# A change to a kernel

A Trainium2 kernel in raw Bass. Each change is traced through the code before it is run; then its result is given, and at the end why.

## The inputs

The reference program's inputs, by name, type and shape:

~~~text
x: float32 [1, 2048, 256]
ctx_1024: float32 [1, 1601, 256]
mask_BxSxS2_ik0: int32 [1, 2048, 1601]
g_xattn: float32 [2]
g_ffn: float32 [2]
L0_xattn_wq: float32 [256, 256]
L0_xattn_bq: float32 [256]
L0_xattn_wk: float32 [256, 256]
L0_xattn_bk: float32 [256]
L0_xattn_wv: float32 [256, 256]
L0_xattn_bv: float32 [256]
L0_xattn_wo: float32 [256, 256]
L0_xattn_bo: float32 [256]
L0_ffn_w1s: float32 [256, 1024]
L0_ffn_w2s: float32 [256, 1024]
L0_ffn_w3s: float32 [1024, 256]
L0_ffn_W1: float32 [8, 256, 1024]
L0_ffn_W2: float32 [8, 256, 1024]
L0_ffn_W3: float32 [8, 1024, 256]
L0_ffn_Wg: float32 [256, 8]
L1_xattn_wq: float32 [256, 256]
L1_xattn_bq: float32 [256]
L1_xattn_wk: float32 [256, 256]
L1_xattn_bk: float32 [256]
L1_xattn_wv: float32 [256, 256]
L1_xattn_bv: float32 [256]
L1_xattn_wo: float32 [256, 256]
L1_xattn_bo: float32 [256]
L1_ffn_W_gate_router: float32 [256, 8]
L1_ffn_expert_bias: float32 [8]
L1_ffn_Wg: float32 [8, 256, 192]
L1_ffn_Wu: float32 [8, 256, 192]
L1_ffn_Wd: float32 [8, 192, 256]
L1_ffn_Wg_s: float32 [256, 192]
L1_ffn_Wu_s: float32 [256, 192]
L1_ffn_Wd_s: float32 [192, 256]
~~~

## The kernel

This version passes the check below. Parts that the changes do not touch are left out, as marked.

~~~python
from contextlib import ExitStack
import concourse.bass as bass
from concourse import mybir
F32 = mybir.dt.float32
BF16 = mybir.dt.bfloat16
I32 = mybir.dt.int32
ALU = mybir.AluOpType
ACT = mybir.ActivationFunctionType
AX = mybir.AxisListType
P = 128
T = 2048
D = 256
S = 1601
H = 16
DK = D // H
DB = D // P
QT = T // P
KT = -(-S // P)
CH = 512
NC = T // CH
HALF = 1024
PART = 3
ROWS = 6 * DK
AUG = ROWS + PART
PIECES = [(0, 401), (401, 400), (801, 400), (1201, 400)]
VW = 32
NEG = -float(2 ** 100)
WINDOW = CH
E = 8
RING = 3
assert sum(n for _, n in PIECES) == S
def keys_of(kt):
    return min(P, S - kt * P)
def wait(eng, sem, value, apart=False):
# ... lines 35 to 41 left out
class Scope:
    used = []
    def __init__(self, nc, ctx, stage):
        self.nc, self.ctx, self.stage = nc, ctx, stage
    def sb(self, name, shape, dt):
        return self.ctx.enter_context(self.nc.sbuf_tensor(f"{self.stage}_{name}", shape, dt))
    def ps(self, name, shape, dt):
        return self.ctx.enter_context(self.nc.psum_tensor(f"{self.stage}_{name}", shape, dt))
    def sem(self, name):
        made = self.ctx.enter_context(self.nc.semaphore(f"{self.stage}_{name}"))
        Scope.used.append(made.num)
        return made
def clear_semaphores(nc):
# ... lines 55 to 62 left out
    with nc.Block() as block:
        @block.gpsimd
        def _(pool):
            for first, end in runs:
                pool.sem_clear(range(first, end))
def make_constants(nc, io, const):
    with ExitStack() as ctx:
        sc = Scope(nc, ctx, "const")
        filled, made, gates_in, gated = sc.sem("filled"), sc.sem("made"), sc.sem("gates_in"), sc.sem("gated")
        raw = sc.sb("raw_gates", [P, 4], F32)
        block = ctx.enter_context(nc.Block())
        @block.gpsimd
        def _(pool):
            pool.memset(const["ident"][:, :], 0.0).then_inc(filled, 1)
            pool.memset(const["ident_bf"][:, :], 0.0).then_inc(filled, 1)
            for n, m in enumerate((const["ident"], const["ident_bf"])):
                pool.wait_ge(filled, n + 1)
# ... lines 80 to 90 stand in the diff
        def _(sp):
            for n, g in enumerate(("g_xattn", "g_ffn")):
                sp.dma_start(raw[:, 2 * n:2 * n + 2],
                             io[g].rearrange("(a n) -> a n", a=1).broadcast_to([P, 2])).then_inc(gates_in, 16)
        @block.scalar
# ... lines 96 to 108 stand in the diff
        c_t = sc.sb("c_t", [P, DB, S], F32)
        wk_t = sc.sb("wk_t", [P, 2, DB, D], F32)
        wv_t = sc.sb("wv_t", [P, DB, 2, D], F32)
        bv = sc.sb("bv", [P, 2, D], F32)
# ... lines 113 to 164 stand in the diff
                    for eb in range(DB):
# ... lines 166 to 244 stand in the diff
    dve.tensor_tensor(rest, full, parts[0], ALU.subtract).then_inc(split, 1)
    dve.wait_ge(split, base + 2)
    dve.tensor_copy(parts[1], rest).then_inc(split, 1)
    dve.wait_ge(split, base + 3)
    dve.tensor_tensor(rest, rest, parts[1], ALU.subtract).then_inc(split, 1)
    dve.wait_ge(split, base + 4)
    dve.tensor_copy(parts[2], rest).then_inc(split, 1)
class Keys:
    def __init__(self, first, size, pieces, late, maxima_at):
        self.first, self.S, self.pieces = first, size, pieces
        self.KT = -(-size // P)
# ... lines 256 to 258 left out
        self.sums_at = min(late + 2, self.KT - 1)
        assert sum(n for _, n in pieces) == size and self.KT % RING == 1
    def keys_of(self, kt):
# ... lines 262 to 329 stand in the diff
        KT = keys.KT
        FIRST = min(8, KT)
        turn = [sc.ps(f"turn{n}", [P, 2 * FIRST * P], BF16) for n in range(2)]
        cut, turned, copied = sc.sem("cut"), sc.sem("turned"), sc.sem("copied")
        block = ctx.enter_context(nc.Block())
        kl = keys.keys_of(KT - 1)
# ... lines 336 to 338 left out
        def _(dve):
            if not whole:
                for t in range(QT):
                    dve.tensor_copy(mask_q[:, t], mask_all[:, t, keys.slice(0, keys.S)]).then_inc(cut, 1)
        @block.tensor
        def _(pe):
            for t in range(QT):
                if not whole:
                    pe.wait_ge(cut, t + 1)
                if t >= 2:
                    pe.wait_ge(copied, len(runs) * (t - 1))
                for kt in range(KT):
                    kn = keys.keys_of(kt)
                    last = pe.transpose(turn[t % 2][0:kn, kt * P:(kt + 1) * P], mask_q[:, t, kt * P:kt * P + kn],
                                        const["ident_bf"][:, :])
                last.then_inc(turned, 1)
        @block.scalar
        def _(act):
            for t in range(QT):
                act.wait_ge(turned, t + 1)
                src = turn[t % 2][:, :].rearrange("p (k q) -> p k q", q=P)
                for p, a, b in runs:
                    act.activation(mask_k[0:p, a:b, t * P:(t + 1) * P], src[0:p, a:b], ACT.Copy).then_inc(copied, 1)
def normalise(nc, const, stage, src, x_nt, x_n):
    with ExitStack() as ctx:
        sc = Scope(nc, ctx, stage)
        LD = 4
# ... lines 366 to 371 left out
        bank = [sc.ps(f"bank{n}", [P, CH], F32) for n in range(4)]
        landed = [sc.sem(f"landed{n}") for n in range(LD)]
        counted, spread, stable, rooted, inverted = (sc.sem(n) for n in ("counted", "spread", "stable", "rooted", "inverted"))
        scaled, turned = sc.sem("scaled"), sc.sem("turned")
        copied = [sc.sem("copied_dve"), sc.sem("copied_act")]
        block = ctx.enter_context(nc.Block())
        x_tiles = src.rearrange("(t p) d -> p t d", p=P)
        per = QT // LD
        @block.sync
        def _(sp):
            for n in range(LD):
                sp.dma_start(x_in[:, n * per:(n + 1) * per], x_tiles[:, n * per:(n + 1) * per]).then_inc(landed[n], 16)
# ... lines 384 to 407 left out
        def _(act):
            act.wait_ge(stable, 1)
            act.activation(std[:, :], var[:, :], ACT.Sqrt).then_inc(rooted, 1)
            for n in range(1, QT // 2, 2):
                copy_out(n, lambda o, i: act.activation(o, i, ACT.Copy), act)
        @block.tensor
        def _(pe):
            for n in range(QT // 2):
                if n >= 4:
                    pe.wait_ge(copied[n % 2], (n - 4) // 2 + 1)
                for t in (2 * n, 2 * n + 1):
                    pe.wait_ge(scaled, t + 1)
                    for b in range(DB):
# ... lines 421 to 437 stand in the diff
                if n >= 4:
                    pe.wait_ge(added, n - 3)
                for db in range(DB):
# ... lines 441 to 463 stand in the diff
    tail_rows = S - (KT - 1) * P
    with ExitStack() as ctx:
        sc = Scope(nc, ctx, f"attend{l}_{KT}")
        k_st = sc.sb("k_st", [AUG, RING, S], BF16)
        q_st = sc.sb("q_st", [AUG, RING, T], BF16)
# ... lines 469 to 472 left out
        junk = sc.sb("junk", [P, RING, PIECES[0][1]], BF16)
        m_rest = sc.sb("m_rest", [QT, P], F32)
        m_part = sc.sb("m_part", [QT, RING, PART, P], BF16)
        o_sb = sc.sb("o_sb", [P, CH], F32)
        inv_sum = sc.sb("inv_sum", [P, RING, NC, NC], F32)
        s_bank = [sc.ps(f"s_bank{n}", [P, HALF], F32) for n in range(2)]
        p_bank = [sc.ps(f"p_bank{n}", [P, CH], F32) for n in range(RING)]
# ... lines 480 to 485 stand in the diff
        entry_ready = sc.sem("entry_ready")
        entry_done = sc.sem("entry_done")
        max_ready = sc.sem("max_ready")
# ... lines 489 to 495 left out
        block = ctx.enter_context(nc.Block())
        LOADS = 9
# ... lines 498 to 540 left out
        def _(sp):
            def load(h, slot):
                ch = bass.ds(h * DK, DK)
                for g, n in GROUPS_K:
                    sp.dma_start(k_st[g * DK:(g + n) * DK, slot], scratch["k"][l, 0:n, ch, keys.slice(0, S)]).then_inc(stack_in[slot], 16)
                for g, n in GROUPS_Q:
                    sp.dma_start(q_st[g * DK:(g + 1) * DK, slot], scratch["q"][n, ch, :]).then_inc(stack_in[slot], 16)
            load(0, 0)
            for kt in range(KT):
                if kt == KT - 1 and tail_rows < P:
# ... lines 551 to 556 stand in the diff
                    prev = (slot - 1) % RING
                    for n in range(PART):
                        sp.dma_start(q_st[ROWS + n:ROWS + n + 1, prev].rearrange("a (t q) -> a t q", q=P),
# ... lines 560 to 566 left out
            for i in range(4):
                body(i, i % RING, True, i >= 2, i >= 1)
            with sp.Fori(4, H - RING, RING) as j:
                for u in range(RING):
# ... lines 571 to 576 stand in the diff
                pool.memset(values[:, KT - 1], 0.0).then_inc(tail_zero, 1)
                pool.wait_ge(tail_zero, 1)
            pool.memset(k_st[ROWS:AUG, :, :], 1.0).then_inc(fixed, 1)
# ... lines 580 to 590 left out
        def _(pe):
            pe.wait_ge(fixed, 3)
            def entry(i, slot, what, n):
                wait(pe, entry_done, entries_before(i) + (n - RING + 1))
                bank = bank_of(i, n)
# ... lines 596 to 603 left out
                else:
                    t, c = divmod(what, NP)
                    k0, kn = PIECES[c]
# ... lines 607 to 609 left out
            def scores(h, hs, kt, half):
                kn = keys_of(kt)
# ... lines 612 to 679 left out
        def _(dve):
# ... lines 681 to 691 left out
            def split_max(i, prev, n):
                wait(dve, entry_ready, entries_before(i) + (n + 1))
                turned = bank_of(i, n)[0:QT, 0:P]
# ... lines 695 to 703 left out
            def norm(i, slot, n):
# ... lines 705 to 709 left out
                dve.tensor_tensor(out, sums[:, :, :, 0:DK], inv_sum[:, slot].unsqueeze(3).to_broadcast([P, NC, NC, DK]),
                                  ALU.mult).then_inc(entry_done, 1)
            def body(i, slot, mx, tail, fresh):
# ... lines 713 to 721 left out
                if mx:
                    wait(dve, entry_done, entries_before(i) + many)
                    dve.tensor_reduce(row_max[:, slot, :], piece_max[:, slot], AX.X, ALU.max).then_inc(max_ready, 1)
            iterations(dve, body)
# ... lines 726 to 756 stand in the diff
        x_in = sc.sb("x_in", [P, QT, D], F32)
        a_t = sc.sb("a_t", [P, DB, T], F32)
        biased = sc.sb("biased", [P, 2, D], F32)
# ... lines 760 to 763 left out
        landed, marked, turned = sc.sem("landed"), sc.sem("marked"), sc.sem("turned")
        copied = sc.sem("copied")
        ready, with_bias, added, stored = sc.sem("ready"), sc.sem("with_bias"), sc.sem("added"), sc.sem("stored")
        block = ctx.enter_context(nc.Block())
        last_head = (H - 1) % RING
        @block.sync
        def _(sp):
            sp.dma_start(x_in[:, :, :], x_src.rearrange("(t p) d -> p t d", p=P)).then_inc(landed, 16)
            for n in range(4):
                sp.wait_ge(added, 4 * (n + 1))
                sp.dma_start(x_dst.rearrange("(t p) d -> p t d", p=P)[:, 4 * n:4 * n + 4],
                             x_out[:, 4 * n:4 * n + 4]).then_inc(stored, 16)
            sp.wait_ge(stored, 64)
# ... lines 777 to 799 left out
        def _(act):
            for n in range(QT // 2):
                act.wait_ge(turned, n + 1)
                act.activation(a_t[:, :, 2 * n * P:2 * (n + 1) * P].rearrange("p b (t q) -> p t b q", t=2),
                               t_bank[n % 4][:, :].rearrange("p (t b q) -> p t b q", t=2, b=DB), ACT.Copy)\
                    .then_inc(copied, 1)
# ... lines 806 to 839 left out
def route_and_share(nc, io, const, scratch, m, x_nt, x_n, acc, place, weight, slot_expert, resident=None):
    l, F, FW, FT, NS, K = m.l, m.F, m.FW, m.FT, m.NS, m.K
    with ExitStack() as ctx:
        sc = Scope(nc, ctx, f"share{l}")
# ... lines 844 to 846 left out
        bias = sc.sb("bias", [P, E], F32)
# ... lines 848 to 854 left out
        total = sc.sb("total", [P, QT, E], F32)
        count = sc.sb("count", [P, E], F32)
        over = sc.sb("over", [P, E, QT], F32)
        slots = sc.sb("slots", [P, E], F32)
        ends = sc.sb("ends", [P, 2, E], F32)
        start = sc.sb("start", [P, E], F32)
        row = sc.sb("row", [P, QT, E], F32)
# ... lines 862 to 872 left out
        router_in, w_in = sc.sem("router_in"), sc.sem("w_in")
# ... lines 874 to 880 left out
        block = ctx.enter_context(nc.Block())
        tiles = [(c, f) for c in range(NC) for f in range(FT)]
# ... lines 883 to 900 left out
        def _(pool):
            pool.wait_ge(placed, K)
            for k in range(K):
                for t in range(QT):
                    pool.indirect_dma_start(scratch["sorted"][l][:, :],
                                            bass.IndirectOffsetOnAxis(ap=place[:, k, t:t + 1], axis=0),
                                            x_n[:, t], None).then_inc(scattered, 16)
            pool.wait_ge(scattered, 16 * K * QT)
# ... lines 909 to 943 left out
        def _(act):
            act.wait_ge(logits_ready, 1)
            act.activation(scores[:, :, :], r_bank[:, :, :], ACT.Copy if l == 0 else ACT.Sigmoid).then_inc(logits_act, 1)
            for n, (c, f) in enumerate(tiles):
                act.wait_ge(gate_up[0], n + 1)
                if n >= 2:
                    act.wait_ge(hid_ready, n - 1)
                act.activation(g_act[:, n % 2], a_bank[n % 2][0:FW, :], m.func).then_inc(activated, 1)
# ... lines 952 to 1043 left out
        sc = Scope(nc, ctx, f"slots{l}")
        w_up = sc.sb("w_up", [P, 2, 2, DB, F], F32)
        w_dn = sc.sb("w_dn", [FW, 2, FT, D], F32)
        rows = sc.sb("rows", [P, 2, D], F32)
# ... lines 1048 to 1067 left out
        block = ctx.enter_context(nc.Block())
        assert NS % 2 == 1
        first = lambda s, n=1: isinstance(s, int) and s < n
# ... lines 1071 to 1249 left out
        sc = Scope(nc, ctx, f"slots{l}")
        rows = sc.sb("rows", [P, NS, D], F32)
# ... lines 1252 to 1263 left out
        block = ctx.enter_context(nc.Block())
# ... lines 1265 to 1279 left out
            tiles = scratch["sorted"][l].rearrange("(t p) d -> p t d", p=P)
# ... lines 1281 to 1390 left out
def collect(nc, const, scratch, m, acc, place, weight, x_src, x_dst):
    l, K = m.l, m.K
    with ExitStack() as ctx:
        sc = Scope(nc, ctx, f"collect{l}")
        back = sc.sb("back", [P, K, QT, D], F32)
        x_in = sc.sb("x_in", [P, QT, D], F32)
        x_landed, summed, final, stored = sc.sem("x_landed"), sc.sem("summed"), sc.sem("final"), sc.sem("stored")
        gathered = const["gathered"][l]
        block = ctx.enter_context(nc.Block())
        @block.gpsimd
        def _(pool):
            for t in range(QT):
                for k in range(K):
                    pool.indirect_dma_start(back[:, k, t], None, scratch["back"][l][:, :],
                                            bass.IndirectOffsetOnAxis(ap=place[:, k, t:t + 1], axis=0))\
                        .then_inc(gathered[t], 16)
            for t in range(QT):
                pool.wait_ge(gathered[t], 16 * K)
        @block.sync
        def _(sp):
            sp.dma_start(x_in[:, :, :], x_src.rearrange("(t p) d -> p t d", p=P)).then_inc(x_landed, 16)
            for n in range(4):
                sp.wait_ge(final, 4 * (n + 1))
                sp.dma_start(x_dst.rearrange("(t p) d -> p t d", p=P)[:, 4 * n:4 * n + 4],
                             acc[:, 4 * n:4 * n + 4]).then_inc(stored, 16)
            sp.wait_ge(stored, 64)
        @block.vector
        def _(dve):
            dve.wait_ge(x_landed, 16)
            for t in range(QT):
# ... lines 1421 to 1428 left out
                dve.scalar_tensor_tensor(out=acc[:, t], in0=acc[:, t], scalar=const["gates"][:, 2 + l:3 + l],
                                         in1=x_in[:, t], op0=ALU.mult, op1=ALU.add).then_inc(final, 1)
def flamingo_kernel(nc, io, out):
    Scope.used.clear()
    scratch = {
        "k": nc.dram_tensor("k_parts", [2, PART, D, S], BF16, kind="Internal").ap(),
        "q": nc.dram_tensor("q_parts", [PART, D, T], BF16, kind="Internal").ap(),
        "v": nc.dram_tensor("v_rows", [2, S, D], F32, kind="Internal").ap(),
        "sorted": [nc.dram_tensor(f"sorted{l}", [Moe(l).NS * P, D], F32, kind="Internal").ap() for l in range(2)],
        "back": [nc.dram_tensor(f"back{l}", [Moe(l).NS * P, D], F32, kind="Internal").ap() for l in range(2)],
    }
    x_mid = [nc.dram_tensor(f"x_mid{n}", [T, D], F32, kind="Internal").ap() for n in range(3)]
    x_of = [io["x"][0]] + x_mid + [out[0]]
    with ExitStack() as ctx:
        sc = Scope(nc, ctx, "keep")
# ... lines 1444 to 1450 stand in the diff
            "gates": sc.sb("gates", [P, 4], F32),
            "wq_t": sc.sb("wq_t", [P, 2, DB, D], F32), "wo_t": sc.sb("wo_t", [P, 2, DB, D], F32),
            "bqk": sc.sb("bqk", [P, 4 * DB], F32),
# ... lines 1454 to 1475 stand in the diff
            with ExitStack() as part:
                keep = Scope(nc, part, f"keep_f{l}")
                m = Moe(l)
                acc = keep.sb("acc", [P, QT, D], F32)
                place, weight = keep.sb("place", [P, m.K, QT], I32), keep.sb("weight", [P, m.K, QT], F32)
# ... lines 1481 to 1485 left out
                with ExitStack() as rows:
                    keep_x = Scope(nc, rows, f"keep_x{l}")
                    x_nt, x_n = keep_x.sb("x_nt", [P, DB, T], F32), keep_x.sb("x_n", [P, QT, D], F32)
# ... lines 1489 to 1500 left out
def kernel(**inputs):
# ... lines 1502 to 1506 left out
    arrays, io = {}, {}
# ... lines 1508 to 1510 left out
        io[name] = nc.dram_tensor(f"in_{name}_dram", a.shape, _mybir.dt.from_np(a.dtype), kind="ExternalInput").ap()
    (shape, dtype), = _OUTS
# ... lines 1513 to 1516 left out
~~~

## The check

Each version is built for the chip and then run in the instruction-level simulator with its race detector on. The run must end, and the outputs must be finite and agree with the reference within bounds. A version can fail by a data race, a semaphore race, a deadlock, NaN or inf, wrong values, a read of memory that it has not written, or a refusal by the build. The simulator fills memory that was never written with NaN and refuses most reads of bytes that still belong to an earlier tile.

## Change 1, to the kernel above

~~~diff
--- before.py
+++ after.py
@@ -80,11 +80,12 @@
                 pool.affine_select(out=m[:, :], in_=m[:, :], compare_op=ALU.not_equal, fill=1.0, base=0,
                                    pattern=[[-1, P]], channel_multiplier=1).then_inc(made, 1)
             pool.memset(const["ones"][:, :], 1.0).then_inc(filled, 1)
+            pool.memset(const["zeros"][:, :], 0.0).then_inc(made, 1)
             pool.memset(const["earlier"][:, :], 1.0).then_inc(filled, 1)
             pool.wait_ge(filled, 4)
             pool.affine_select(out=const["earlier"][:, :], in_=const["earlier"][:, :], compare_op=ALU.is_gt, fill=0.0,
                                base=0, pattern=[[1, P]], channel_multiplier=-1).then_inc(made, 1)
-            pool.wait_ge(made, 3)
+            pool.wait_ge(made, 4)
             for n in range(const["number"].shape[1]):
                 pool.memset(const["number"][:, n:n + 1], float(n)).then_inc(made, 1)
         @block.sync
@@ -96,13 +97,12 @@
         def _(act):
             act.wait_ge(gates_in, 32)
             act.activation(const["gates"][:, :], raw[:, :], ACT.Tanh).then_inc(gated, 1)
-def prepare_context(nc, io, const, scratch):
+def prepare_context(nc, io, const, scratch, mask_q, unseen):
     with ExitStack() as ctx:
         sc = Scope(nc, ctx, "ctx")
-        names = [f"L{l}_xattn_w{w}" for l in range(2) for w in "qkvo"]
-        NW = len(names)
-        ZR = 4
-        zeros = sc.sb("zeros", [P, ZR, D], F32)
+        order = "vkqo"
+        names = [f"L{l}_xattn_w{w}" for w in order for l in range(2)]
+        NW, LOADS, VR = len(names), 4, 4
         w_nat = sc.sb("w_nat", [P, NW, DB, D], F32)
         b_nat = sc.sb("b_nat", [2 * DB * 2, P], F32)
         c_nat = sc.sb("c_nat", [P, KT, D], F32)
@@ -113,52 +113,67 @@
         k_full = sc.sb("k_full", [P, DB, S], F32)
         k_rest = sc.sb("k_rest", [P, DB, S], F32)
         k_part = sc.sb("k_part", [P, PART, DB, S], BF16)
-        v_out = sc.sb("v_out", [P, KT, 2, D], F32)
-        bank = [sc.ps(f"bank{n}", [P, CH], F32) for n in range(8)]
-        w_in, b_in, c_in, bv_in = sc.sem("w_in"), sc.sem("b_in"), sc.sem("c_in"), sc.sem("bv_in")
+        v_out = sc.sb("v_out", [P, VR, 2, D], F32)
+        raw = sc.sb("raw", [P, 2, S], I32)
+        tile_sum = sc.sb("tile_sum", [P, S], BF16)
+        ones = sc.sb("ones", [P, 1], BF16)
+        bank = [sc.ps(f"bank{n}", [P, CH], F32) for n in range(4)]
+        w_in = [sc.sem(f"w_in_{w}") for w in order]
+        b_in, bv_in = sc.sem("b_in"), sc.sem("bv_in")
+        c_in = [sc.sem(f"c_in{n}") for n in range(LOADS)]
         turned, copied = sc.sem("turned"), sc.sem("copied")
+        b_turned, b_copied = sc.sem("b_turned"), sc.sem("b_copied")
         c_turned, c_copied = sc.sem("c_turned"), sc.sem("c_copied")
         k_ready, k_copied = sc.sem("k_ready"), sc.sem("k_copied")
         v_ready, v_added = sc.sem("v_ready"), sc.sem("v_added")
-        split, stored = sc.sem("split"), sc.sem("stored")
-        zeroed, cleared = sc.sem("zeroed"), sc.sem("cleared")
+        v_stored = [sc.sem(f"v_stored{n}") for n in range(VR)]
+        split = sc.sem("split")
+        k_stored = [sc.sem(f"k_stored{b}") for b in range(DB)]
+        landed = [sc.sem("landed0"), sc.sem("landed1")]
+        made, merged, one_made = sc.sem("made"), sc.sem("merged"), sc.sem("one_made")
         block = ctx.enter_context(nc.Block())
-        KCH = PIECES
+        units = [(l, b) for l in range(2) for b in range(DB)]
+        chunks = [(l, b, c) for l, b in units for c in range(len(PIECES))]
+        per = -(-(KT - 1) // LOADS)
         @block.gpsimd
         def _(pool):
-            pool.memset(zeros[:, :, :], 0.0).then_inc(zeroed, 1)
+            pool.memset(ones[:, :], 1.0).then_inc(one_made, 1)
+            pool.wait_ge(made, 1)
+            pool.tensor_copy(tile_sum[:, :], mask_q[:, 0]).then_inc(merged, 1)
+            for t in range(1, QT):
+                pool.wait_ge(made, t + 1)
+                pool.wait_ge(merged, t)
+                pool.tensor_tensor(tile_sum[:, :], tile_sum[:, :], mask_q[:, t], ALU.add).then_inc(merged, 1)
         @block.sync
         def _(sp):
+            def load_mask(t):
+                if t >= 2:
+                    sp.wait_ge(made, t - 1)
+                sp.dma_start(raw[:, t % 2], io["mask_BxSxS2_ik0"][0, t * P:(t + 1) * P, :]).then_inc(landed[t % 2], 16)
             for n, name in enumerate(names):
-                sp.dma_start(w_nat[:, n], io[name].rearrange("(b p) d -> p b d", p=P)).then_inc(w_in, 16)
-            for n, name in enumerate(["L0_xattn_bq", "L0_xattn_bk", "L1_xattn_bq", "L1_xattn_bk"]):
-                sp.dma_start(b_nat[DB * n:DB * n + DB, :], io[name].rearrange("(b p) -> b p", p=P)).then_inc(b_in, 16)
-            sp.wait_ge(zeroed, 1)
-            clears = 0
-            for rows in scratch["sorted"]:
-                tiles = rows.rearrange("(t p) d -> p t d", p=P)
-                for t in range(0, tiles.shape[1], ZR):
-                    n = min(ZR, tiles.shape[1] - t)
-                    sp.dma_start(tiles[:, t:t + n], zeros[:, 0:n]).then_inc(cleared, 16)
-                    clears += 1
-            for l in range(2):
+                sp.dma_start(w_nat[:, n], io[name].rearrange("(b p) d -> p b d", p=P)).then_inc(w_in[n // 2], 16)
+                if n == 3:
+                    load_mask(0)
+                    load_mask(1)
+            for kt in range(KT):
+                kn = keys_of(kt)
+                sp.wait_ge(v_added, kt + 1)
+                sp.dma_start(scratch["v"][:, kt * P:kt * P + kn, :].rearrange("l p d -> p l d"), v_out[0:kn, kt % VR])\
+                    .then_inc(v_stored[kt % VR], 16)
+                load_mask(kt + 2)
+            load_mask(QT - 1)
+            for n, (l, b) in enumerate(units):
                 for part in range(PART):
-                    sp.wait_ge(split, 5 * l + (1, 3, 5)[part])
-                    for b in range(DB):
-                        sp.dma_start(scratch["k"][l, part, b * P:(b + 1) * P, :], k_part[:, part, b]).then_inc(stored, 16)
-            sp.wait_ge(v_added, KT)
-            for l in range(2):
-                sp.dma_start(scratch["v"][l, 0:(KT - 1) * P, :].rearrange("(t p) d -> p t d", p=P),
-                             v_out[:, 0:KT - 1, l]).then_inc(stored, 16)
-                sp.dma_start(scratch["v"][l, (KT - 1) * P:S, :], v_out[0:keys_of(KT - 1), KT - 1, l]).then_inc(stored, 16)
-            sp.wait_ge(stored, 16 * (2 * PART * DB + 4))
-            sp.wait_ge(cleared, 16 * clears)
-        def k_tiles():
-            return [(l, b, c) for l in range(2) for b in range(DB) for c in range(len(KCH))]
+                    sp.wait_ge(split, 5 * n + (1, 3, 5)[part])
+                    sp.dma_start(scratch["k"][l, part, b * P:(b + 1) * P, :], k_part[:, part, b]).then_inc(k_stored[b], 16)
+            for n in range(VR):
+                sp.wait_ge(v_stored[n], 16 * len(range(n, KT, VR)))
+            for b in range(DB):
+                sp.wait_ge(k_stored[b], 16 * 2 * PART)
         @block.tensor
         def _(pe):
-            pe.wait_ge(w_in, 16 * NW)
-            for n in range(NW):
+            def turn_weight(n):
+                pe.wait_ge(w_in[n // 2], 32)
                 if n >= 2:
                     pe.wait_ge(copied, n - 1)
                 for db in range(DB):
@@ -166,79 +181,106 @@
                         last = pe.transpose(bank[n % 2][:, db * D + eb * P:db * D + (eb + 1) * P],
                                             w_nat[:, n, eb, db * P:(db + 1) * P], const["ident"][:, :])
                 last.then_inc(turned, 1)
-            pe.wait_ge(b_in, 64)
-            last = pe.transpose(bank[2][:, 0:4 * DB], b_nat[:, :], const["ident"][0:4 * DB, 0:4 * DB]).then_inc(turned, 1)
-            pe.wait_ge(c_in, 32)
             for kt in range(KT):
+                pe.wait_ge(c_in[kt // per if kt < KT - 1 else LOADS - 1], 16 if kt < KT - 1 else 32)
                 if kt >= 2:
                     pe.wait_ge(c_copied, kt - 1)
                 kn = keys_of(kt)
                 for db in range(DB):
-                    last = pe.transpose(bank[4 + kt % 2][:, db * P:db * P + kn], c_nat[0:kn, kt, db * P:(db + 1) * P],
+                    last = pe.transpose(bank[2 + kt % 2][:, db * P:db * P + kn], c_nat[0:kn, kt, db * P:(db + 1) * P],
                                         const["ident"][0:kn, 0:kn])
                 last.then_inc(c_turned, 1)
-            pe.wait_ge(copied, NW + 1)
+            pe.wait_ge(b_in, 64)
+            pe.transpose(unseen[:, 0:4 * DB], b_nat[:, :], const["ident"][0:4 * DB, 0:4 * DB]).then_inc(b_turned, 1)
+            for n in range(4):
+                turn_weight(n)
+            pe.wait_ge(copied, 2)
             pe.wait_ge(c_copied, KT)
-            for n, (l, b, c) in enumerate(k_tiles()):
-                if n >= 2:
-                    pe.wait_ge(k_copied, n - 1)
-                k0, kn = KCH[c]
-                for db in range(DB):
-                    last = pe.matmul(bank[n % 2][:, 0:kn], wk_t[:, l, db, b * P:(b + 1) * P], c_t[:, db, k0:k0 + kn],
-                                     start=(db == 0), stop=(db == DB - 1))
-                last.then_inc(k_ready, 1)
             for kt in range(KT):
                 if kt >= 2:
                     pe.wait_ge(v_added, kt - 1)
                 kn = keys_of(kt)
                 for db in range(DB):
-                    last = pe.matmul(bank[6 + kt % 2][0:kn, :], c_t[:, db, kt * P:kt * P + kn],
+                    last = pe.matmul(bank[2 + kt % 2][0:kn, :], c_t[:, db, kt * P:kt * P + kn],
                                      wv_t[:, db].rearrange("p l d -> p (l d)"), start=(db == 0), stop=(db == DB - 1))
                 last.then_inc(v_ready, 1)
+            pe.wait_ge(copied, 4)
+            for n, (l, b, c) in enumerate(chunks):
+                if n >= 2:
+                    pe.wait_ge(k_copied, n - 1)
+                k0, kn = PIECES[c]
+                for db in range(DB):
+                    last = pe.matmul(bank[n % 2][:, 0:kn], wk_t[:, l, db, b * P:(b + 1) * P], c_t[:, db, k0:k0 + kn],
+                                     start=(db == 0), stop=(db == DB - 1))
+                last.then_inc(k_ready, 1)
+            pe.wait_ge(k_copied, len(chunks))
+            for n in range(4, NW):
+                turn_weight(n)
+            pe.wait_ge(one_made, 1)
+            pe.wait_ge(b_copied, 1)
+            pe.wait_ge(merged, QT)
+            for k0 in range(0, S, CH):
+                kn = min(CH, S - k0)
+                pe.matmul(unseen[0:1, k0:k0 + kn], ones[:, :], tile_sum[:, k0:k0 + kn], start=True, stop=True)
         @block.scalar
         def _(act):
-            act.dma_start(c_nat[:, 0:KT - 1], io["ctx_1024"][0, 0:(KT - 1) * P, :].rearrange("(t p) d -> p t d", p=P))\
-                .then_inc(c_in, 16)
-            act.dma_start(c_nat[0:keys_of(KT - 1), KT - 1], io["ctx_1024"][0, (KT - 1) * P:S, :]).then_inc(c_in, 16)
+            for n in range(LOADS):
+                a, b = n * per, min((n + 1) * per, KT - 1)
+                act.dma_start(c_nat[:, a:b], io["ctx_1024"][0, a * P:b * P, :].rearrange("(t p) d -> p t d", p=P))\
+                    .then_inc(c_in[n], 16)
+            act.dma_start(c_nat[0:keys_of(KT - 1), KT - 1], io["ctx_1024"][0, (KT - 1) * P:S, :])\
+                .then_inc(c_in[LOADS - 1], 16)
+            for n, name in enumerate(["L0_xattn_bq", "L0_xattn_bk", "L1_xattn_bq", "L1_xattn_bk"]):
+                act.dma_start(b_nat[DB * n:DB * n + DB, :], io[name].rearrange("(b p) -> b p", p=P)).then_inc(b_in, 16)
             for l in range(2):
                 for dst, name in ((bv[:, l], f"L{l}_xattn_bv"), (const["bo"][:, l], f"L{l}_xattn_bo")):
                     act.dma_start(dst, io[name].rearrange("(a n) -> a n", a=1).broadcast_to([P, D])).then_inc(bv_in, 16)
-            for n in range(NW):
-                l, w = divmod(n, 4)
-                dst = (const["wq_t"][:, l], wk_t[:, l], wv_t[:, :, l], const["wo_t"][:, l])[w]
+            def copy_weight(n):
+                w, l = divmod(n, 2)
+                dst = (wv_t[:, :, l], wk_t[:, l], const["wq_t"][:, l], const["wo_t"][:, l])[w]
                 act.wait_ge(turned, n + 1)
                 act.activation(dst, bank[n % 2][:, :].rearrange("p (b d) -> p b d", b=DB), ACT.Copy).then_inc(copied, 1)
-            act.wait_ge(turned, NW + 1)
-            act.activation(const["bqk"][:, :], bank[2][:, 0:4 * DB], ACT.Copy).then_inc(copied, 1)
-            act.wait_ge(copied, NW + 1)
-            for n, (l, b, c) in enumerate(k_tiles()):
-                k0, kn = KCH[c]
+            act.wait_ge(b_turned, 1)
+            act.activation(const["bqk"][:, :], unseen[:, 0:4 * DB], ACT.Copy).then_inc(b_copied, 1)
+            for n in range(4):
+                copy_weight(n)
+            act.wait_ge(b_copied, 1)
+            for n, (l, b, c) in enumerate(chunks):
+                k0, kn = PIECES[c]
                 act.wait_ge(k_ready, n + 1)
-                if c == 0 and b == 0 and l == 1:
-                    act.wait_ge(split, 2)
+                if c == 0 and l == 1:
+                    act.wait_ge(split, 5 * b + 2)
                 act.activation(k_full[:, b, k0:k0 + kn], bank[n % 2][:, 0:kn], ACT.Identity,
                                bias=const["bqk"][:, (2 * l + 1) * DB + b:(2 * l + 1) * DB + b + 1]).then_inc(k_copied, 1)
+            for n in range(4, NW):
+                copy_weight(n)
         @block.vector
         def _(dve):
+            def convert(t):
+                dve.wait_ge(landed[t % 2], 16 * (t // 2 + 1))
+                dve.tensor_scalar(mask_q[:, t], raw[:, t % 2], 0.0, NEG, ALU.is_equal, ALU.mult).then_inc(made, 1)
             for kt in range(KT):
                 kn = keys_of(kt)
                 dve.wait_ge(c_turned, kt + 1)
                 dve.tensor_copy(c_t[:, :, kt * P:kt * P + kn],
-                                bank[4 + kt % 2][:, 0:DB * P].rearrange("p (b k) -> p b k", b=DB)[:, :, 0:kn])\
+                                bank[2 + kt % 2][:, 0:DB * P].rearrange("p (b k) -> p b k", b=DB)[:, :, 0:kn])\
                     .then_inc(c_copied, 1)
-            def split_keys(l):
-                dve.wait_ge(k_copied, 2 * 4 * (l + 1))
-                if l:
-                    dve.wait_ge(stored, 16 * PART * DB)
-                split_parts(dve, k_full[:, :, :], k_rest[:, :, :], [k_part[:, n] for n in range(PART)], split, 5 * l)
-            split_keys(0)
             dve.wait_ge(bv_in, 64)
-            split_keys(1)
             for kt in range(KT):
                 kn = keys_of(kt)
                 dve.wait_ge(v_ready, kt + 1)
-                dve.tensor_tensor(v_out[0:kn, kt].rearrange("p l d -> p (l d)"), bank[6 + kt % 2][0:kn, :],
+                if kt >= VR:
+                    dve.wait_ge(v_stored[kt % VR], 16 * (kt // VR))
+                dve.tensor_tensor(v_out[0:kn, kt % VR].rearrange("p l d -> p (l d)"), bank[2 + kt % 2][0:kn, :],
                                   bv[0:kn].rearrange("p l d -> p (l d)"), ALU.add).then_inc(v_added, 1)
+                convert(kt)
+            for t in range(KT, QT):
+                convert(t)
+            for n, (l, b) in enumerate(units):
+                dve.wait_ge(k_copied, len(PIECES) * (n + 1))
+                if l:
+                    dve.wait_ge(k_stored[b], 16 * PART)
+                split_parts(dve, k_full[:, b], k_rest[:, b], [k_part[:, part, b] for part in range(PART)], split, 5 * n)
 def split_parts(dve, full, rest, parts, split, base):
     dve.tensor_copy(parts[0], full).then_inc(split, 1)
     dve.wait_ge(split, base + 1)
@@ -262,68 +304,31 @@
         return min(P, self.S - kt * P)
     def slice(self, k0, size):
         return slice(k0, k0 + size) if isinstance(self.first, int) else bass.ds(self.first + k0, size)
-def scan_mask(nc, io, const, mask_q, window):
-    with ExitStack() as ctx:
-        sc = Scope(nc, ctx, "scan")
-        RAW = 3
-        raw = sc.sb("raw", [P, RAW, S], I32)
-        ones = sc.sb("ones", [P, 1], BF16)
-        key_int = sc.sb("key_int", [1, S], I32)
-        key = sc.sb("key", [1, S], F32)
-        unseen = sc.sb("unseen", [1, 2, S], F32)
-        junk = sc.sb("junk", [1, 2, S], F32)
-        ends = sc.sb("ends", [1, 4], F32)
-        total = sc.ps("total", [1, 4 * CH], F32)
-        landed = [sc.sem(f"landed{n}") for n in range(RAW)]
-        made, one_made, summed, numbered, stepped = (sc.sem(n) for n in ("made", "one_made", "summed", "numbered", "stepped"))
-        FAR = 4096.0
-        block = ctx.enter_context(nc.Block())
-        @block.sync
-        def _(sp):
-            for t in range(QT):
-                if t >= RAW:
-                    sp.wait_ge(made, t - RAW + 1)
-                sp.dma_start(raw[:, t % RAW], io["mask_BxSxS2_ik0"][0, t * P:(t + 1) * P, :])\
-                    .then_inc(landed[t % RAW], 16)
-        @block.gpsimd
-        def _(pool):
-            pool.memset(ones[:, :], 1.0).then_inc(one_made, 1)
-            pool.iota(key_int[:, :], pattern=[[1, S]], base=0, channel_multiplier=0).then_inc(numbered, 1)
-            pool.wait_ge(numbered, 1)
-            pool.tensor_copy(key[:, :], key_int[:, :]).then_inc(numbered, 1)
-        @block.tensor
-        def _(pe):
-            pe.wait_ge(one_made, 1)
-            for t in range(QT):
-                pe.wait_ge(made, t + 1)
-                for k0 in range(0, S, CH):
-                    kn = min(CH, S - k0)
-                    last = pe.matmul(total[:, k0:k0 + kn], ones[:, :], mask_q[:, t, k0:k0 + kn], start=(t == 0),
-                                     stop=(t == QT - 1))
-            last.then_inc(summed, 1)
-        @block.vector
-        def _(dve):
-            for t in range(QT):
-                dve.wait_ge(landed[t % RAW], 16 * (t // RAW + 1))
-                dve.tensor_scalar(mask_q[:, t], raw[:, t % RAW], 0.0, NEG, ALU.is_equal, ALU.mult).then_inc(made, 1)
-            dve.wait_ge(summed, 1)
-            dve.wait_ge(numbered, 2)
-            for n in range(2):
-                dve.tensor_scalar(unseen[:, n], total[:, 0:S], NEG * (T - 0.5), (-FAR, FAR)[n], ALU.is_lt, ALU.mult)\
-                    .then_inc(stepped, 1)
-            dve.wait_ge(stepped, 2)
-            dve.tensor_tensor(junk[:, 0], unseen[:, 0], key[:, :], ALU.add).then_inc(stepped, 1)
-            dve.tensor_tensor(junk[:, 1], unseen[:, 1], key[:, :], ALU.add).then_inc(stepped, 1)
-            dve.wait_ge(stepped, 4)
-            dve.tensor_reduce(ends[:, 0:1], junk[:, 1], AX.X, ALU.min).then_inc(stepped, 1)
-            dve.tensor_reduce(ends[:, 1:2], junk[:, 0], AX.X, ALU.max).then_inc(stepped, 1)
-            dve.wait_ge(stepped, 6)
-            dve.tensor_scalar(ends[:, 2:3], ends[:, 0:1], float(S - WINDOW), None, ALU.min).then_inc(stepped, 1)
-            dve.wait_ge(stepped, 7)
-            dve.scalar_tensor_tensor(out=ends[:, 3:4], in0=ends[:, 2:3], scalar=float(WINDOW), in1=ends[:, 1:2],
-                                     op0=ALU.add, op1=ALU.is_gt).then_inc(stepped, 1)
-            dve.wait_ge(stepped, 8)
-            dve.tensor_copy(window[:, :], ends[:, 2:4]).then_inc(stepped, 1)
+FAR = 4096.0
+def number_seen(pool, row_in, row, key_int, key, score, numbered, scored):
+    pool.iota(key_int[:, :], pattern=[[1, S]], base=0, channel_multiplier=0).then_inc(numbered, 1)
+    pool.wait_ge(numbered, 1)
+    pool.tensor_copy(key[:, :], key_int[:, :]).then_inc(numbered, 1)
+    pool.wait_ge(row_in, 1)
+    for n, far in enumerate((FAR, -FAR)):
+        pool.tensor_scalar(score[:, n], row[:, :], NEG * (T - 0.5), far, ALU.is_lt, ALU.mult).then_inc(numbered, 1)
+    pool.wait_ge(numbered, 4)
+    for n in range(2):
+        pool.tensor_tensor(score[:, n], score[:, n], key[:, :], ALU.add).then_inc(scored, 1)
+def find_window(dve, score, ends, window, scored, stepped):
+    first, last, start, fits, room = (ends[:, n:n + 1] for n in range(5))
+    dve.wait_ge(scored, 2)
+    dve.tensor_reduce(first, score[:, 0], AX.X, ALU.min).then_inc(stepped, 1)
+    dve.tensor_reduce(last, score[:, 1], AX.X, ALU.max).then_inc(stepped, 1)
+    dve.wait_ge(stepped, 2)
+    dve.tensor_scalar(start, first, float(S - WINDOW), None, ALU.min).then_inc(stepped, 1)
+    dve.wait_ge(stepped, 3)
+    dve.scalar_tensor_tensor(out=room, in0=start, scalar=float(WINDOW), in1=last, op0=ALU.add, op1=ALU.subtract)\
+        .then_inc(stepped, 1)
+    dve.wait_ge(stepped, 4)
+    dve.tensor_scalar(fits, room, 0.0, None, ALU.is_gt).then_inc(stepped, 1)
+    dve.wait_ge(stepped, 5)
+    dve.tensor_copy(window[:, :], ends[:, 2:4]).then_inc(stepped, 1)
 def prepare_mask(nc, const, keys, mask_all, mask_q, mask_k):
     with ExitStack() as ctx:
         sc = Scope(nc, ctx, f"mask{keys.KT}")
@@ -421,17 +426,28 @@
                         last = pe.transpose(bank[n % 4][:, ((t % 2) * DB + b) * P:((t % 2) * DB + b + 1) * P],
                                             x_n[:, t, b * P:(b + 1) * P], const["ident"][:, :])
                 last.then_inc(turned, 1)
-def project_queries(nc, const, scratch, l, x_nt):
+def project_queries(nc, const, scratch, l, x_nt, unseen=None, window=None):
     with ExitStack() as ctx:
         sc = Scope(nc, ctx, f"q{l}")
         full = sc.sb("full", [P, DB, T], F32)
         rest = sc.sb("rest", [P, DB, T], F32)
         part = sc.sb("part", [P, PART, DB, T], BF16)
+        bias = sc.sb("bias", [P, DB], F32)
         bank = [sc.ps(f"bank{n}", [P, CH], F32) for n in range(4)]
         ready, added, split, stored = sc.sem("ready"), sc.sem("added"), sc.sem("split"), sc.sem("stored")
+        bias_ready, numbered, scored, stepped = (sc.sem(n) for n in ("bias_ready", "numbered", "scored", "stepped"))
+        if unseen is not None:
+            key_int, key, score = sc.sb("key_int", [1, S], I32), sc.sb("key", [1, S], F32), sc.sb("score", [1, 2, S], F32)
+            row, row_in = sc.sb("row", [1, S], F32), sc.sem("row_in")
+            ends = sc.sb("ends", [1, 5], F32)
         block = ctx.enter_context(nc.Block())
         tiles = [(b, c) for b in range(DB) for c in range(NC)]
+        halves = [(b, c) for b in range(DB) for c in range(0, NC, 2)]
         scale = float(DK) ** -0.5
+        @block.gpsimd
+        def _(pool):
+            if unseen is not None:
+                number_seen(pool, row_in, row, key_int, key, score, numbered, scored)
         @block.tensor
         def _(pe):
             for n, (b, c) in enumerate(tiles):
@@ -441,23 +457,33 @@
                     last = pe.matmul(bank[n % 4][:, :], const["wq_t"][:, l, db, b * P:(b + 1) * P],
                                      x_nt[:, db, c * CH:(c + 1) * CH], start=(db == 0), stop=(db == DB - 1))
                 last.then_inc(ready, 1)
+        @block.scalar
+        def _(act):
+            if unseen is not None:
+                act.activation(row[:, :], unseen[0:1, 0:S], ACT.Copy).then_inc(row_in, 1)
+            act.activation(bias[:, :], const["bqk"][:, 2 * l * DB:(2 * l + 1) * DB], ACT.Copy, scale=scale)\
+                .then_inc(bias_ready, 1)
+            act.wait_ge(bias_ready, 1)
+            for n, (b, c) in enumerate(tiles):
+                act.wait_ge(ready, n + 1)
+                act.activation(full[:, b, c * CH:(c + 1) * CH], bank[n % 4][:, :], ACT.Identity, bias=bias[:, b:b + 1],
+                               scale=scale).then_inc(added, 1)
         @block.vector
         def _(dve):
-            for n, (b, c) in enumerate(tiles):
-                dve.wait_ge(ready, n + 1)
-                dve.tensor_scalar(full[:, b, c * CH:(c + 1) * CH], bank[n % 4][:, :],
-                                  const["bqk"][:, 2 * l * DB + b:2 * l * DB + b + 1], scale, ALU.add, ALU.mult)\
-                    .then_inc(added, 1)
-            for b in range(DB):
-                dve.wait_ge(added, NC * (b + 1))
-                split_parts(dve, full[:, b], rest[:, b], [part[:, n, b] for n in range(PART)], split, 5 * b)
+            for n, (b, c) in enumerate(halves):
+                at = slice(c * CH, (c + 2) * CH)
+                dve.wait_ge(added, 2 * (n + 1))
+                split_parts(dve, full[:, b, at], rest[:, b, at], [part[:, k, b, at] for k in range(PART)], split, 5 * n)
+            if unseen is not None:
+                find_window(dve, score, ends, window, scored, stepped)
         @block.sync
         def _(sp):
-            for b in range(DB):
-                for n in range(PART):
-                    sp.wait_ge(split, 5 * b + (1, 3, 5)[n])
-                    sp.dma_start(scratch["q"][n, b * P:(b + 1) * P, :], part[:, n, b]).then_inc(stored, 16)
-            sp.wait_ge(stored, 16 * DB * PART)
+            for n, (b, c) in enumerate(halves):
+                at = slice(c * CH, (c + 2) * CH)
+                for k in range(PART):
+                    sp.wait_ge(split, 5 * n + (1, 3, 5)[k])
+                    sp.dma_start(scratch["q"][k, b * P:(b + 1) * P, at], part[:, k, b, at]).then_inc(stored, 16)
+            sp.wait_ge(stored, 16 * len(halves) * PART)
 def attend(nc, const, scratch, l, keys, attn, row_max, mask_q=None, mask_k=None):
     masked = mask_q is not None
     S, KT, LATE, PIECES, NP, keys_of = keys.S, keys.KT, keys.late, keys.pieces, len(keys.pieces), keys.keys_of
@@ -480,6 +506,7 @@
         o_bank = sc.ps("o_bank", [P, CH], F32)
         stack_in = [sc.sem(f"stack_in{n}") for n in range(RING)]
         values_in = sc.sem("values_in")
+        cleared = sc.sem("cleared")
         tail_zero = sc.sem("tail_zero")
         fixed = sc.sem("fixed")
         v_ready = sc.sem("v_ready")
@@ -551,6 +578,14 @@
                     sp.wait_ge(tail_zero, 1)
                 sp.dma_start(values[0:keys_of(kt), kt], scratch["v"][l, keys.slice(kt * P, keys_of(kt)), :])\
                     .then_inc(values_in, 16)
+            clears = 0
+            for tiles in scratch["sorted"] if l == 0 else []:
+                count = tiles.shape[0] // P
+                for t in range(0, count, 8):
+                    n = min(8, count - t)
+                    sp.dma_start(tiles[t * P:(t + n) * P, :].rearrange("(t p) d -> p t d", p=P),
+                                 const["zeros"][:, :].unsqueeze(1).to_broadcast([P, n, D])).then_inc(cleared, 16)
+                    clears += 1
             def body(i, slot, mx, tail, fresh):
                 if fresh:
                     wait(sp, max_split, i * 3)
@@ -571,6 +606,8 @@
                     body(j + u, (4 + u) % RING, True, True, True)
             for i in range(H - RING, H + 1):
                 body(i, i % RING, True, True, True)
+            if clears:
+                sp.wait_ge(cleared, 16 * clears)
         @block.gpsimd
         def _(pool):
             if tail_rows < P:
@@ -726,31 +763,26 @@
 def enter_branch(nc):
     for eng in (nc.sync, nc.gpsimd, nc.tensor, nc.scalar, nc.vector):
         eng.nop(nofuse=True)
-def attend_masked(nc, io, const, scratch, everything, attn, row_max):
-    with ExitStack() as part:
-        sc = Scope(nc, part, "keep_mask")
-        mask_all = sc.sb("mask_all", [P, QT, S], BF16)
-        window = sc.sb("window", [1, 2], I32)
-        scan_mask(nc, io, const, mask_all, window)
-        start = nc.values_load(window[0:1, 0:1], min_val=0, max_val=S - WINDOW)
-        fits = nc.values_load(window[0:1, 1:2], min_val=0, max_val=1)
-        clear_semaphores(nc)
-        with nc.If(fits == 1):
-            enter_branch(nc)
-            with ExitStack() as masks:
-                keys = Keys(start, WINDOW, [(0, WINDOW)], 2, (0, 2))
-                sm = Scope(nc, masks, "window")
-                mask_q, mask_k = sm.sb("mask_q", [P, QT, keys.S], BF16), sm.sb("mask_k", [P, keys.KT, T], BF16)
-                prepare_mask(nc, const, keys, mask_all, mask_q, mask_k)
-                attend(nc, const, scratch, 0, keys, attn, row_max, mask_q, mask_k)
-        with nc.Else():
-            enter_branch(nc)
-            with ExitStack() as masks:
-                sm = Scope(nc, masks, "everything")
-                mask_k = sm.sb("mask_k", [P, KT, T], BF16)
-                prepare_mask(nc, const, everything, mask_all, mask_all, mask_k)
-                attend(nc, const, scratch, 0, everything, attn, row_max, mask_all, mask_k)
-        clear_semaphores(nc)
+def attend_masked(nc, const, scratch, everything, attn, row_max, mask_all, window):
+    start = nc.values_load(window[0:1, 0:1], min_val=0, max_val=S - WINDOW)
+    fits = nc.values_load(window[0:1, 1:2], min_val=0, max_val=1)
+    clear_semaphores(nc)
+    with nc.If(fits == 1):
+        enter_branch(nc)
+        with ExitStack() as masks:
+            keys = Keys(start, WINDOW, [(0, WINDOW)], 2, (0, 2))
+            sm = Scope(nc, masks, "window")
+            mask_q, mask_k = sm.sb("mask_q", [P, QT, keys.S], BF16), sm.sb("mask_k", [P, keys.KT, T], BF16)
+            prepare_mask(nc, const, keys, mask_all, mask_q, mask_k)
+            attend(nc, const, scratch, 0, keys, attn, row_max, mask_q, mask_k)
+    with nc.Else():
+        enter_branch(nc)
+        with ExitStack() as masks:
+            sm = Scope(nc, masks, "everything")
+            mask_k = sm.sb("mask_k", [P, KT, T], BF16)
+            prepare_mask(nc, const, everything, mask_all, mask_all, mask_k)
+            attend(nc, const, scratch, 0, everything, attn, row_max, mask_all, mask_k)
+    clear_semaphores(nc)
 def project_out(nc, const, l, attn, row_max, x_src, x_dst):
     with ExitStack() as ctx:
         sc = Scope(nc, ctx, f"out{l}")
@@ -1444,7 +1476,7 @@
         const = {
             "ident": sc.sb("ident", [P, P], F32), "ident_bf": sc.sb("ident_bf", [P, P], BF16),
             "number": sc.sb("number", [P, Moe(1).NS], F32),
-            "ones": sc.sb("ones", [P, P], F32),
+            "ones": sc.sb("ones", [P, P], F32), "zeros": sc.sb("zeros", [P, D], F32),
             "earlier": sc.sb("earlier", [P, P], F32),
             "scattered": [ctx.enter_context(nc.semaphore(f"scattered{l}")) for l in range(2)],
             "gathered": [[ctx.enter_context(nc.semaphore(f"gathered{l}_{t}")) for t in range(QT)] for l in range(2)],
@@ -1454,22 +1486,27 @@
             "bo": sc.sb("bo", [P, 2, D], F32),
         }
         make_constants(nc, io, const)
-        prepare_context(nc, io, const, scratch)
+        everything = Keys(0, S, PIECES, 4, (1, 2))
         for l in range(2):
             if l:
                 clear_semaphores(nc)
             with ExitStack() as part:
-                keep = Scope(nc, part, f"keep_q{l}")
-                x_nt, x_n = keep.sb("x_nt", [P, DB, T], F32), keep.sb("x_n", [P, QT, D], F32)
-                normalise(nc, const, f"norm_q{l}", x_of[2 * l], x_nt, x_n)
-                project_queries(nc, const, scratch, l, x_nt)
-            with ExitStack() as part:
-                sp = Scope(nc, part, f"keep_a{l}")
-                attn = sp.sb("attn", [P, QT, D], F32)
-                row_max = sp.sb("row_max", [P, RING, QT], F32)
-                everything = Keys(0, S, PIECES, 4, (1, 2))
+                layer = Scope(nc, part, f"keep_a{l}")
+                mask_all = unseen = window = None
                 if l == 0:
-                    attend_masked(nc, io, const, scratch, everything, attn, row_max)
+                    mask_all, window = layer.sb("mask_all", [P, QT, S], BF16), layer.sb("window", [1, 2], I32)
+                with ExitStack() as queries:
+                    keep = Scope(nc, queries, f"keep_q{l}")
+                    if l == 0:
+                        unseen = keep.ps("unseen", [P, 4 * CH], F32)
+                        prepare_context(nc, io, const, scratch, mask_all, unseen)
+                    x_nt, x_n = keep.sb("x_nt", [P, DB, T], F32), keep.sb("x_n", [P, QT, D], F32)
+                    normalise(nc, const, f"norm_q{l}", x_of[2 * l], x_nt, x_n)
+                    project_queries(nc, const, scratch, l, x_nt, unseen, window)
+                attn = layer.sb("attn", [P, QT, D], F32)
+                row_max = layer.sb("row_max", [P, RING, QT], F32)
+                if l == 0:
+                    attend_masked(nc, const, scratch, everything, attn, row_max, mask_all, window)
                 else:
                     attend(nc, const, scratch, l, everything, attn, row_max)
                 project_out(nc, const, l, attn, row_max, x_of[2 * l], x_of[2 * l + 1])
~~~

### Trace

1. Hunks in order:
 - `make_constants`: a `zeros` memset on `made`, and the wait goes from 3 to 4.
 - `prepare_context`: weight order `vkqo`, four PSUM banks plus `unseen`, sems `w_in[4]`, `c_in[4]`, `b_turned`, `b_copied`, `v_stored[4]`, `k_stored[2]`, `landed[2]`, `made`, `merged`. `v_out` becomes a ring of 4. The mask load and conversion move in, and Pool sums the tiles.
 - `scan_mask` becomes `number_seen` and `find_window`.
 - `project_queries`: bias moves to ScalarE, splits go by halves of T, and the window search is added.
 - `attend`: clears `sorted` from `const["zeros"]`, sem `cleared`.
 - `attend_masked` and `flamingo_kernel`: scopes are rearranged.

2. Constants. `made` gets two identity selects, zeros and earlier: 4, matching `pool.wait_ge(made, 4)`. `filled` gets ident, ident_bf, ones and earlier: 4, unchanged. Counts agree.

3. Weight loads. `w_in[n // 2]` receives DMAs n=0,1 for v, 2,3 for k, and so on. `pe.wait_ge(w_in[n // 2], 32)` asks for the full total of both, so no partial wait exists there.

4. Context loads. `per = -(-(KT - 1) // LOADS)` = 12/4 = 3.
 - The loop issues tiles 0-2, 3-5, 6-8 and 9-11 on `c_in[0]` to `c_in[3]`, 16 each.
 - The tail DMA then increments `c_in[LOADS - 1]`, so `c_in[3]` has a second 16.
 - Neither DMA waits for the other; both are issued back to back from the Activation queue.

5. What does PE wait for? At kt=0: `c_in[0]` ≥ 16, one DMA, sound. At kt=5: `c_in[1]` ≥ 16, sound. At kt=9: `c_in[3]` ≥ 16, while two in-flight DMAs together give 32. At kt=12: `c_in[3]` ≥ 32, the total, sound.

6. Can the kt=9 wait be met without tiles 9-11? The Trainium skill's DMA page says that two DMAs in flight sharing one semaphore can satisfy a wait for the first through the second's increments, and that completion is not FIFO per issuing engine.
 - The tail has 1601 - 1536 = 65 partitions; the largest divisor up to 16 is 13, so the sequencer posts 3 at once and 13 engines add the rest.
 - The tail alone could give 16, or a mixture could. PE then transposes `c_nat[0:kn, 9, ...]` before all of it has landed.
 - Could another wait order the two? The other PE wait in that loop is `c_copied, kt - 1`, which concerns earlier tiles only. No printed line closes it. This is a semaphore race, certain as a structure because the increments are unordered on every schedule.

7. Mask ring. `load_mask(t)` waits `made` ≥ t-1, the conversion of tile t-2.
 - t=2 is issued after v store 0, needing `made` 1.
 - In trip kt=12, t=14 needs `made` 13, which `convert(12)` gives. t=15 needs 14, from `convert(13)`, whose data was loaded in trip 11.
 - Each `landed` sem has one DMA in flight, since the load of t follows the conversion of t-2, which waited for its landing. No cycle and no mixture.

8. V ring. DVE at kt=4 waits `v_stored[0]` ≥ 16; at kt=12 it waits ≥ 48. Stores to one slot are separated by that DVE wait, so each count has one meaning. The final waits are 16×4 for slot 0 and 16×3 for the others.

9. PE and ScalarE order. ScalarE waits `b_turned`; PE transposes the biases after the context, needing `b_in` 64, whose DMAs are already issued by ScalarE. `copied` 2 means both wv halves, `copied` 4 both wk halves. V matmuls reuse banks 2 and 3 after `c_copied` = KT; K matmuls reuse banks 0 and 1 after `copied` 4. Weights 4-7 wait for `k_copied` = 16. No wait cycle appears.

10. Key splits. Unit order is (0,0), (0,1), (1,0), (1,1). ScalarE overwrites `k_full[:, b]` at l=1 after `split` ≥ 5b+2, past both reads of it. DVE reuses `k_part` after `k_stored[b]` ≥ 48, all three l=0 stores; the l=1 stores come only after later splits, so that wait is unambiguous.

11. `unseen`. `pe.wait_ge(b_copied, 1)` precedes its overwrite, and `merged` QT precedes the read of `tile_sum`. Sums of at most 16 × 2^100 are exact in BF16. PSUM: 4 banks for `unseen` plus 4 local in each of the three stages is 8. Each 512-column matmul stays in one bank.

12. SBUF in `prepare_context`: about 122,000 bytes of its own, mask 51,232, constants near 14,000; that is about 187,000 of roughly 212,992. The attention total cannot be formed, but its visible growth there is the 1,024-byte `zeros`.

13. Window. `numbered` 4 covers iota, copy and both threshold ops before the in-place adds. `score[:, 0]` carries FAR for the minimum and `score[:, 1]` carries -FAR for the maximum. `ends[2:4]` is start and fits; `room` > 0 equals the old comparison. Pool reads the SBUF `row`, not PSUM, after `row_in`.

14. Queries. ScalarE computes scale·x + scale·b, equal to the old formula. DVE waits `added` 2(n+1) for each half, and `split` bases are 5n. These agree.

15. Clearing. `cleared` is waited only at its total, and the zero-step dimension is on a source, which may repeat. It ends before `attend` does.

16. Forecast. Everything else traced closes. The fault is `c_in[3]`, shared by two concurrent DMAs with a wait at 16. It is met early, in the first stage, and the detector should report a wait that different increments can meet. The same gap could be named a data race on `c_nat`, but the semaphore is the direct cause.

Verdict before the run: it fails with a semaphore race (chance of passing: 8 in 100).

### Result

The version failed with a semaphore race.

~~~text
SemaphoreRace: PE (I-313) waits for semaphore $147 ctx_c_in3 >= 16, which can be met by Activation (I-475) (incremented it to 16) and also by Activation (I-476) (incremented it to 32): on hardware the wait may pass after either.
~~~

## Trying a fix

Steps 4 and 6 found this fault: $147 is `ctx_c_in3`, PE's wait for 16 is the one at kt=9, and Activation I-475 and I-476 are its two loads. The repair needs the total, 32, before tile 9; this costs no further semaphore.

~~~diff
--- before.py
+++ after.py
@@ -183,5 +183,5 @@
                 last.then_inc(turned, 1)
             for kt in range(KT):
-                pe.wait_ge(c_in[kt // per if kt < KT - 1 else LOADS - 1], 16 if kt < KT - 1 else 32)
+                pe.wait_ge(c_in[min(kt // per, LOADS - 1)], 16 if kt // per < LOADS - 1 else 32)
                 if kt >= 2:
                     pe.wait_ge(c_copied, kt - 1)
~~~

Tiles 0 to 8 still wait for 16 on a semaphore with one load. Tiles 9 to 12 now wait for 32, which needs both loads of `c_in[3]` in full, so no mixture can pass. Both loads are issued before ScalarE waits for anything, so no deadlock arises, and no memory is added. The risk left is a fault in a later stage that this early stop hid, above all in left-out lines. Chance of passing: 85 in 100.

The patched version passed the check.

The run confirms that waiting for the total of `c_in[3]` clears the report and that it hid no second fault that this check finds; the patched version was not run on a chip. It cures the fault. The wait for 16 stood at kt 10 and 11 too. Tiles 9 to 11 now wait for the tail as well. Giving the tail a semaphore of its own would be another place to mend.

## Why change 1 failed

Where DMAs alone raise a semaphore, a wait below the total is safe only if each increment that it does not count is ordered after the wait, or after the increments that it counts. That rule is the check's, and the Trainium skill's DMA page states its hardware side. Before the change one `pe.wait_ge(c_in, 32)` asked for both context loads ahead of the first tile. By that page a chip could be harmed too: PE could transpose rows of `c_nat` that have not landed (not run).

The trace in hindsight. The deciding step was 6, prepared by 4 and 5; their finding holds. Of the two ways that step 6 names, the mixture is the one that the Trainium skill's DMA page supports on a chip: the tail's 3 early increments and 13 of the larger load's make 16 while three engines still write. The tail alone could not give 16, because on each of its 13 engines its increment lands after the larger load's.

Step 7 holds too: the load of t=14, issued in trip 12, waits `t - 1` = 13, and tile 13, which `convert(13)` reads, was loaded in trip 11. Step 12's "about 122,000 bytes" can be recounted from the printed declarations; its "constants near 14,000" rests partly on `Moe(1).NS`, which is left out.

The patched version keeps everything else, and its pass settles the doubts of steps 7 to 15 for the simulator.

To carry over. When one load is cut into several DMAs with a semaphore each, check whether a leftover piece shares a semaphore with another piece in flight; unless something orders the pieces, every wait on that semaphore must then ask for the total of both.
